# A change to a kernel

A Trainium2 kernel in Tile for eight cores. Each change is traced through the code before it is run; then its result is given, and at the end why.

## The inputs

From the reference program:

~~~python
kernel_name = 'mk_conv_preact_d1_conv_nchw512_483e7f'
_drawn_inputs = setup_float32
def setup_float32(seed: int = 0):
    np.random.seed(seed)
    _w = jnp.asarray
    def _rec_inputs():
        import jax
        import jax.numpy as jnp
        _gk = jax.random.key(0)
        x = -0.0006322 + 1.001 * jax.random.normal(jax.random.fold_in(_gk, 1), (2, 512, 53, 53), jnp.float32)
        return x
    x = _rec_inputs()
    def _L0_conv_setup():
        import jax, jax.numpy as jnp
        import numpy as np
        B, C, H, W = (2, 512, 53, 53)
        N_HEADS = 8
        D_HEAD = C // N_HEADS
        key = jax.random.key(0)
        k1, k2, k3, k4 = jax.random.split(key, 4)
        scale = D_HEAD ** (-0.5)
        return {'x': jax.random.normal(k1, (B, C, H, W), dtype=jnp.float32), 'w_in': jax.random.normal(k2, (3 * C, C), dtype=jnp.float32) * 0.02, 'pos_h': jax.random.normal(k3, (H, D_HEAD), dtype=jnp.float32) * scale, 'pos_w': jax.random.normal(k4, (W, D_HEAD), dtype=jnp.float32) * scale}
    _L0_conv_all = _L0_conv_setup()
    _L0_conv_in = {k: v for k, v in _L0_conv_all.items() if k in ('w_in', 'pos_h', 'pos_w', )}
    del _L0_conv_all
    return {
        "x": x,
        "L0_conv_w_in": _L0_conv_in["w_in"],
        "L0_conv_pos_h": _L0_conv_in["pos_h"],
        "L0_conv_pos_w": _L0_conv_in["pos_w"],
    }
def setup_float32(seed=0):
    import zlib
    import numpy as np
    out = dict(_drawn_inputs(seed))
    spreads = {}
    factors = {'L0_conv_pos_h': 8.0, 'L0_conv_pos_w': 8.0}
    for name, (base, spread) in spreads.items():
        noise = np.random.default_rng([zlib.crc32(name.encode()), seed]).standard_normal(out[name].shape)
        drawn = base * np.exp(spread * noise) if base else spread * noise
        out[name] = jnp.asarray(drawn.astype(out[name].dtype))
    for name, factor in factors.items():
        out[name] = (out[name] * factor).astype(out[name].dtype)
    return out
def setup_inputs():
    return {k: jnp.asarray(v).astype(jnp.bfloat16) for k, v in setup_float32(0).items()}
~~~

## The kernel

This version passes the check below.

~~~python
import concourse.bass as bass
from concourse import mybir
FP32 = mybir.dt.float32
BF16 = mybir.dt.bfloat16
ALU = mybir.AluOpType
ACTF = mybir.ActivationFunctionType
ET = mybir.EngineType
HW = 2809
HWP = 2816
NJ = 22
IB = [(0, 512), (512, 512), (1024, 512), (1536, 512), (2048, 505), (2553, 256)]
CH = [(0, 512), (512, 512), (1024, 512), (1536, 512), (2048, 512), (2560, 256)]
SHIFT = 44.0
DV = 1864
WARM = 6
def input_shard_spec():
    return {"x": ("core_a", None, None, None)}
def kernel(tc, ins, outs):
    nc = tc.nc
    x, w_in, pos_h, pos_w = ins["x"], ins["L0_conv_w_in"], ins["L0_conv_pos_h"], ins["L0_conv_pos_w"]
    out = outs[0]
    pid = nc.partition_id()
    xv = x[:, :, :, :].rearrange("b (t p) h w -> p (b t) (h w)", p=128)
    outv = out[:, :, :, :].rearrange("b (t p) h w -> p (b t) (h w)", p=128)
    hp = pid % 4
    with (
        tc.tile_pool(name="const", bufs=1) as cp,
        tc.tile_pool(name="big", bufs=1) as big,
        tc.tile_pool(name="ptile", bufs=28) as pp,
        tc.tile_pool(name="psum_s", bufs=12) as sp,
        tc.tile_pool(name="fin", bufs=1) as fin,
        tc.tile_pool(name="pss", bufs=2, space=bass.MemoryType.PSUM) as pss,
        tc.tile_pool(name="psb", bufs=1, space=bass.MemoryType.PSUM) as psb,
    ):
        evs = [big.tile([128, 8, n], BF16, name=f"ev{k}") for k, (_, n) in enumerate(IB)]
        r2 = cp.tile([128, 8, 2], FP32, name="r2")
        xt = big.tile([128, 4, HWP], BF16, name="xt")
        xo = big.tile([128, HW], BF16, name="xo")
        wr = big.tile([128, 3, 512], BF16, name="wr")
        ph = cp.tile([53, 2, 64], BF16, name="ph")
        pw = cp.tile([53, 2, 64], BF16, name="pw")
        ident = cp.tile([128, 128], BF16, name="ident")
        gB = cp.tile([128, 128], FP32, name="gB")
        epst = cp.tile([128, 1], FP32, name="epst")
        vaug = big.tile([128, NJ, 2, 64], BF16, name="vaug")
        ones = cp.tile([128, 2, 64], BF16, name="ones")
        wT = big.tile([128, 4, 384], BF16, name="wT")
        wS = big.tile([128, 4, 384], BF16, name="wS")
        embT = big.tile([128, HWP], FP32, name="embT")
        phT = cp.tile([128, 53], FP32, name="phT")
        pwT = cp.tile([128, 53], FP32, name="pwT")
        qT = big.tile([128, HWP], BF16, name="qT")
        kT = big.tile([128, HWP], BF16, name="kT")
        bqv = cp.tile([128, 2], FP32, name="bqv")
        scr = big.tile([128, 1152], BF16, name="scr")
        def B(i, shape, dt, name):
            return psb.tile(shape, dt, name=name, tag=f"b{i}")
        with tc.collective(replica_groups=[list(range(8))], shared_outs=[e[:] for e in evs] + [r2[:]], sems=7) as cc, \
                tc.manual_schedule(engines={ET.PE, ET.DVE, ET.Activation, ET.Pool}):
            nc.scalar.preload_act_table_set("natural_log_exp_and_others")
            nc.scalar.dma_start(out=ph[:], in_=pos_h[:, :].unsqueeze(1).broadcast_to([53, 2, 64]))
            nc.scalar.dma_start(out=pw[:], in_=pos_w[:, :].unsqueeze(1).broadcast_to([53, 2, 64]))
            nc.sync.dma_start(out=xo[:, 0:DV], in_=xv[:, bass.ds(hp, 1), 0:DV])
            nc.sync.dma_start(out=xo[:, DV:HW], in_=xv[:, bass.ds(hp, 1), DV:HW])
            for g in (1, 0, 2):
                nc.sync.dma_start(out=wr[:, g, :], in_=w_in[bass.ds(hp * 128 + g * 512, 128), :])
            nc.sync.dma_start(out=xt[:, :, 0:512], in_=xv[:, :, 0:512])
            nc.vector.memset(ident[:], 1.0)
            nc.vector.memset(gB[:], DV / (16.0 * HW))
            nc.vector.memset(epst[:], 1e-5)
            nc.vector.memset(ones[:], 1.0)
            nc.vector.memset(embT[:, HW:HWP], 0.0)
            nc.gpsimd.affine_select(out=ident[:], in_=ident[:], compare_op=ALU.is_equal, fill=0.0, base=0,
                                    pattern=[[-1, 128]], channel_multiplier=1)
            gBv = gB[:].rearrange("p (a b) -> p a b", b=16)
            nc.gpsimd.affine_select(out=gBv, in_=gBv, compare_op=ALU.is_ge, fill=0.0, base=0,
                                    pattern=[[-16, 8], [0, 16]], channel_multiplier=1)
            nc.gpsimd.affine_select(out=gBv, in_=gBv, compare_op=ALU.is_ge, fill=0.0, base=15,
                                    pattern=[[16, 8], [0, 16]], channel_multiplier=-1)
            nc.gpsimd.affine_select(out=ones[:, 1, :], in_=ones[:, 1, :], compare_op=ALU.is_ge, fill=0.0,
                                    base=HW - 128 * (NJ - 1) - 1, pattern=[[0, 64]], channel_multiplier=-1)
            for i, (src, dst) in enumerate(((ph, phT), (pw, pwT))):
                pt2 = B(i, [128, 1024], BF16, "ptp")
                nc.tensor.transpose(pt2[:, 0:53], src[:].rearrange("p a b -> p (a b)"), ident[0:53, 0:53])
                nc.scalar.activation(dst[:], pt2[:, 0:53], ACTF.Copy, scale=0.125)
            def emb_rows(r0, rn):
                nc.gpsimd.tensor_tensor(
                    out=embT[:, r0 * 53:(r0 + rn) * 53].rearrange("p (a b) -> p a b", b=53),
                    in0=phT[:, r0:r0 + rn].unsqueeze(2).broadcast_to([128, rn, 53]),
                    in1=pwT[:].unsqueeze(1).broadcast_to([128, rn, 53]), op=ALU.add)
            emb_rows(0, 10)
            emb_rows(10, 22)
            bst = cp.tile([128, 4, 6], FP32, name="bst")
            mv = cp.tile([128, 2], FP32, name="mv")
            asum = cp.tile([128, 2], FP32, name="asum")
            gst = cp.tile([128, 2], FP32, name="gst")
            mr = cp.tile([128, 2], FP32, name="mr")
            nv = cp.tile([128, 1], FP32, name="nv")
            rm = cp.tile([128, 4, 2], FP32, name="rm")
            mb = cp.tile([128, 4], BF16, name="mb")
            q4 = DV // 4
            for ci in range(4):
                nc.vector.bn_stats(bst[:, ci, :], xo[:, ci * q4:(ci + 1) * q4])
            nc.scalar.activation(scr[:, 0:HW - DV], xo[:, DV:HW], ACTF.Identity, scale=1.0 / DV, accum_out=asum[:, 0:1])
            nc.scalar.activation(scr[:, 0:HW - DV], xo[:, DV:HW], ACTF.Square, scale=DV ** -0.5, accum_out=asum[:, 1:2])
            nc.vector.bn_aggr(mv[:], bst[:].rearrange("p a b -> p (a b)"))
            nc.vector.scalar_tensor_tensor(out=mv[:, 1:2], in0=mv[:, 0:1], scalar=mv[:, 0:1], in1=mv[:, 1:2],
                                           op0=ALU.mult, op1=ALU.add)
            for c0, cn in ((512, 1024), (1536, HW - 1536)):
                nc.scalar.dma_start(out=xt[:, :, c0:c0 + cn], in_=xv[:, :, c0:c0 + cn])
            wtp = []
            for g in (1, 0, 2):
                pt = B(g, [128, 2, 4, 128], BF16, "wtp")
                for t in range(4):
                    nc.tensor.transpose(pt[:, 0, t, :], wr[:, g, t * 128:(t + 1) * 128], ident[:])
                wtp.append((g, pt))
            gp = B(3, [128, 512], FP32, "gp")
            nc.tensor.matmul(gp[:, 0:2], lhsT=gB[:], rhs=mv[:], start=True, stop=False)
            nc.tensor.matmul(gp[:, 0:2], lhsT=gB[:], rhs=asum[:], start=False, stop=True)
            nc.vector.tensor_copy(gst[:], gp[:, 0:2])
            nc.vector.scalar_tensor_tensor(out=nv[:], in0=gst[:, 0:1], scalar=gst[:, 0:1], in1=gst[:, 1:2],
                                           op0=ALU.mult, op1=ALU.subtract)
            nc.scalar.activation(nv[:], nv[:], ACTF.Ln, scale=-1.0, bias=epst[:])
            nc.scalar.activation(mr[:, 1:2], nv[:], ACTF.Exp, scale=-0.5)
            nc.vector.tensor_copy(mr[:, 0:1], gst[:, 0:1])
            inc = cc.remote_dma_broadcast_einops(r2[:], mr[:], remote_sem=cc.sems[6], repeat="R p f -> S p R f")
            cc.wait_inc(cc.sems[6], inc, acquire=[r2[:]])
            for g, pt in wtp:
                nc.vector.tensor_copy(wT[:, :, g * 128:(g + 1) * 128], pt[:, 0, :, :])
            wu = pss.tile([128, 2, 512], FP32, name="S")
            for _ in range(WARM):
                nc.tensor.matmul(wu[:, 0, :], lhsT=ident[:], rhs=xt[:, 0, 0:512], start=True, stop=True)
            nc.gpsimd.tensor_copy(rm[:], r2[:, bass.ds((pid // 4) * 4, 4), :])
            emb_rows(32, 21)
            nc.gpsimd.memset(xt[:, :, HW:HWP], 0.0)
            for t in range(4):
                if t == 3:
                    nc.scalar.activation(wS[:, t, 0:256], wT[:, t, 0:256], ACTF.Copy, scale=rm[:, t, 1:2])
                else:
                    nc.vector.tensor_scalar(wS[:, t, 0:256], wT[:, t, 0:256], rm[:, t, 1:2], None, op0=ALU.mult)
            nc.vector.tensor_scalar(mb[:], rm[:, :, 0], -1.0, None, op0=ALU.mult)
            nc.scalar.activation(wS[:, 3, 256:384], wT[:, 3, 256:384], ACTF.Copy, scale=rm[:, 3, 1:2])
            def mm_q(qp, c0, cn):
                for t in range(4):
                    nc.tensor.matmul(qp, lhsT=wS[:, t, 0:128], rhs=xt[:, t, c0:c0 + cn], start=(t == 0), stop=(t == 3))
            def mm_k(kp, c0, cn):
                for t in range(4):
                    nc.tensor.matmul(kp, lhsT=wS[:, t, 128:256], rhs=xt[:, t, c0:c0 + cn], start=(t == 0), stop=(t == 3))
            def ev_k(kp, c0, cn):
                nc.vector.scalar_tensor_tensor(out=kT[:, c0:c0 + cn], in0=kp, scalar=8.0, in1=embT[:, c0:c0 + cn],
                                               op0=ALU.mult, op1=ALU.add)
            def bias(bp, col, w0):
                for t in range(4):
                    nc.tensor.matmul(bp[:, 0:1], lhsT=wS[:, t, w0:w0 + 128], rhs=mb[:, t:t + 1], start=(t == 0), stop=(t == 3))
                nc.vector.tensor_copy(bqv[:, col:col + 1], bp[:, 0:1])
            def proj_q(c, b):
                c0, cn = CH[c]
                qp = B(b, [128, 512], FP32, "qp")
                mm_q(qp[:, 0:cn], c0, cn)
                nc.vector.tensor_scalar(qT[:, c0:c0 + cn], qp[:, 0:cn], bqv[:, 0:1], None, op0=ALU.add)
            def proj_k(c, b):
                c0, cn = CH[c]
                kp = B(b, [128, 512], FP32, "kp")
                mm_k(kp[:, 0:cn], c0, cn)
                ev_k(kp[:, 0:cn], c0, cn)
            def proj_v(c, b):
                vp = B(b, [128, 4, 128], FP32, "vp")
                n = min(4, NJ - 4 * c)
                for jj in range(n):
                    j = 4 * c + jj
                    for t in range(4):
                        nc.tensor.matmul(vp[:, jj, :], lhsT=xt[:, t, j * 128:(j + 1) * 128], rhs=wS[:, t, 256:384],
                                         start=(t == 0), stop=(t == 3))
                nc.vector.tensor_copy(vaug[:, c * 4:c * 4 + n, :, :],
                                      vp[:, 0:n, :].rearrange("p a (h d) -> p a h d", h=2))
            steps = []
            for k, (i0, n) in enumerate(IB):
                per = 2 if n == 256 else 1
                for j0 in range(0, NJ, per):
                    steps.append((k, j0, per))
            nst = len(steps)
            def paired(s):
                k, j0, per = steps[s]
                return (j0 // per) % 2 == 1 and j0 < NJ - 2
            Pt, St, acc, lac = {}, {}, {}, {}
            def emit_S(s):
                k, j0, per = steps[s]
                i0, n = IB[k]
                S = pss.tile([128, 2, 512], FP32, name="S")
                for jj in range(per):
                    j = j0 + jj
                    for c in range(2):
                        for h in range(2):
                            o = slice(64 * h, 64 * h + 64)
                            nc.tensor.matmul(S[64 * c:64 * c + 64, h, jj * n:jj * n + n],
                                             lhsT=kT[o, j * 128 + 64 * c:j * 128 + 64 * c + 64],
                                             rhs=qT[o, i0:i0 + n], start=True, stop=True)
                P = pp.tile([128, 2, 512], BF16, name="P")
                nc.scalar.activation(P[:, :, 0:per * n], S[:, :, 0:per * n], ACTF.Exp, bias=-SHIFT)
                Pt[s] = P
            def emit_sum(s):
                k, j0, per = steps[s]
                m = IB[k][1] * per
                t = sp.tile([128, 2, 512], BF16, name="ps")
                nc.vector.tensor_tensor(out=t[:, :, 0:m], in0=Pt[s - 1][:, :, 0:m], in1=Pt[s][:, :, 0:m], op=ALU.add)
                St[s] = t
            def emit_av(s):
                k, j0, per = steps[s]
                n = IB[k][1]
                if j0 == 0:
                    acc[k] = B(2 * (k % 2), [128, 512], FP32, "acc")
                for jj in range(per):
                    j = j0 + jj
                    for h in range(2):
                        nc.tensor.matmul(acc[k][64 * h:64 * h + 64, 0:n], lhsT=vaug[:, j, h, :],
                                         rhs=Pt[s][:, h, jj * n:jj * n + n], start=(j == 0), stop=(j == NJ - 1))
            def emit_l(s):
                k, j0, per = steps[s]
                n = IB[k][1]
                single = not paired(s)
                src = Pt[s] if single else St[s]
                if k not in lac:
                    lac[k] = B(2 * (k % 2) + 1, [128, 512], FP32, "lac")
                    first = True
                else:
                    first = False
                for u in range(per):
                    end = single and j0 + u == NJ - 1
                    for h in range(2):
                        nc.tensor.matmul(lac[k][64 * h:64 * h + 64, 0:n], lhsT=ones[:, 1 if end else 0, :],
                                         rhs=src[:, h, u * n:u * n + n], start=(first and u == 0), stop=end)
            def fin_tasks(k):
                i0, n = IB[k]
                lastb = k == len(IB) - 1
                o = fin.tile([128, 512], FP32, name="o")
                rc = fin.tile([128, 512], FP32, name="rc")
                res = fin.tile([128, 512], BF16, name="res")
                def rec(a, b):
                    nc.vector.reciprocal(rc[:, a:b], lac[k][:, a:b])
                def mul():
                    nc.vector.tensor_tensor(out=o[:, 0:n], in0=acc[k][:, 0:n], in1=rc[:, 0:n], op=ALU.mult)
                def send():
                    eng = nc.vector
                    eng.scalar_tensor_tensor(out=res[:, 0:n], in0=o[:, 0:n], scalar=bqv[:, 1:2], in1=xo[:, i0:i0 + n],
                                             op0=ALU.add, op1=ALU.add)
                    ev = evs[k]
                    inc = cc.remote_dma_broadcast_einops(ev[:], res[:, 0:n], remote_sem=cc.sems[k], repeat="R p f -> S p R f")
                    cc.wait_inc(cc.sems[k], inc, acquire=[ev[:]])
                    nc.sync.dma_start(out=outv[:, :, i0:i0 + n], in_=ev[:])
                if lastb:
                    h = n // 2
                    def rec_last():
                        nc.scalar.activation(rc[:, h:n], lac[k][:, h:n], ACTF.Ln)
                        nc.scalar.activation(rc[:, h:n], rc[:, h:n], ACTF.Exp, scale=-1.0)
                        rec(0, h)
                    return [(0.85, rec_last), (0.35, mul), (0.35, send)]
                t = [(0.45, lambda a=a: rec(a, min(a + 64, n))) for a in range(0, n, 64)]
                return t + [(0.6, mul), (0.6, send)]
            kp = B(0, [128, 512], FP32, "kp")
            mm_k(kp[:, 0:256], 0, 256)
            ev_k(kp[:, 0:256], 0, 256)
            bias(B(3, [128, 512], FP32, "bp"), 0, 0)
            qp = B(1, [128, 512], FP32, "qp")
            mm_q(qp[:, 0:512], 0, 512)
            nc.scalar.activation(qT[:, 256:512], qp[:, 256:512], ACTF.Identity, bias=bqv[:, 0:1])
            nc.vector.tensor_scalar(qT[:, 0:256], qp[:, 0:256], bqv[:, 0:1], None, op0=ALU.add)
            kp = B(2, [128, 512], FP32, "kp")
            mm_k(kp[:, 0:256], 256, 256)
            emit_S(0)
            ev_k(kp[:, 0:256], 256, 256)
            emit_S(1)
            for t in range(3):
                nc.vector.tensor_scalar(wS[:, t, 256:384], wT[:, t, 256:384], rm[:, t, 1:2], None, op0=ALU.mult)
            SC, EX = 0.265, 0.904
            tm = {"pe": 0.0, "dve": 0.0}
            te = {0: EX, 1: 2 * EX}
            vready = {}
            bq = [3, 0, 1, 2]
            cnt = [0]
            cur = [-1]
            def free_bank():
                cnt[0] += 1
                if cur[0] < 0:
                    return bq[(cnt[0] - 1) % 4]
                return 2 * ((cur[0] + 1) % 2) + cnt[0] % 2
            def did(cost):
                tm["pe"] += cost
            def dve(cost, after):
                tm["dve"] = max(tm["dve"], after + 0.15) + cost
                return tm["dve"] + 0.15
            def t_k(c):
                proj_k(c, free_bank())
                did(1.06 * CH[c][1] / 512)
                dve(0.62, tm["pe"])
            def t_q(c):
                proj_q(c, free_bank())
                did(1.06 * CH[c][1] / 512)
                dve(0.66, tm["pe"])
            def t_v(c):
                proj_v(c, free_bank())
                did(1.1)
                vready[c] = dve(0.6, tm["pe"])
            def t_b():
                bias(B(free_bank(), [128, 512], FP32, "bp"), 1, 256)
                did(0.12)
            proj = [(4 * c - 2, 1.06, lambda c=c: t_k(c)) for c in range(1, 6)]
            proj += [(4 * c + 3.5, 1.1, lambda c=c: t_v(c)) for c in range(6)]
            proj += [(22 * c - 3, 1.06, lambda c=c: t_q(c)) for c in range(1, 6)]
            proj += [(27, 0.12, t_b)]
            proj.sort(key=lambda t: t[0])
            avq, lq, finq = [], [], []
            lready = {}
            left = {}
            for s2, (k, j0, per) in enumerate(steps):
                avq.append(s2)
                left[k] = left.get(k, 0) + 1
                if paired(s2) or j0 >= NJ - 2:
                    lq.append(s2)
                    left[k] += 1
            avq.reverse()
            lq.reverse()
            def done(k):
                left[k] -= 1
                if left[k] == 0:
                    finq.extend(fin_tasks(k))
            def acost(s2):
                k, j0, per = steps[s2]
                return 0.265 * per * IB[k][1] / 512
            def try_av(force=False):
                if not avq:
                    return None
                s2 = avq[-1]
                k, j0, per = steps[s2]
                if s2 not in te:
                    return None
                if not force and te[s2] + 0.15 > tm["pe"]:
                    return None
                if any(j // 4 not in vready for j in range(j0, j0 + per)):
                    return None
                if not force and k == 0 and vready[j0 // 4] > tm["pe"]:
                    return None
                return s2
            def try_l(force=False):
                if not lq:
                    return None
                s2 = lq[-1]
                if s2 not in te:
                    return None
                r = lready.get(s2) if paired(s2) else te[s2] + 0.15
                if r is None or (not force and r > tm["pe"]):
                    return None
                return s2
            def run_av():
                s2 = avq.pop()
                cur[0] = max(cur[0], steps[s2][0])
                emit_av(s2)
                did(acost(s2))
                done(steps[s2][0])
            def run_l():
                s2 = lq.pop()
                cur[0] = max(cur[0], steps[s2][0])
                emit_l(s2)
                did(acost(s2))
                done(steps[s2][0])
            def sums(s):
                if s >= 0 and paired(s):
                    emit_sum(s)
                    lready[s] = dve(0.61, te[s])
            def fill(limit, s):
                while True:
                    a, l = try_av(), try_l()
                    if proj and (proj[0][0] <= s + 6 or (a is None and l is None)) and proj[0][0] <= s + 30:
                        if tm["pe"] + proj[0][1] > limit:
                            return
                        proj.pop(0)[2]()
                        continue
                    if a is None and l is None:
                        return
                    if l is not None and (a is None or l <= a):
                        if tm["pe"] + acost(l) > limit:
                            return
                        run_l()
                    else:
                        if tm["pe"] + acost(a) > limit:
                            return
                        run_av()
            for s in range(2, nst):
                sums(s - 2)
                npop = 0
                while finq and npop < 2 and tm["dve"] < te[s - 2] + 0.3:
                    c, fn = finq.pop(0)
                    fn()
                    tm["dve"] = max(tm["dve"], tm["pe"]) + c
                    npop += 1
                while proj and proj[0][0] <= s:
                    proj.pop(0)[2]()
                while avq and avq[-1] <= s - 26:
                    run_av()
                fill(te[s - 1] - SC - 0.2, s)
                emit_S(s)
                k, j0, per = steps[s]
                tm["pe"] = max(tm["pe"], te[s - 2] + 0.12) + SC
                te[s] = max(te[s - 1], tm["pe"] + 0.22) + 0.05 + 0.8333e-3 * 2 * per * IB[k][1]
            sums(nst - 2)
            sums(nst - 1)
            while avq or lq:
                a, l = try_av(True), try_l(True)
                if l is not None and (a is None or l <= a or l <= nst - 2):
                    run_l()
                else:
                    run_av()
            while finq:
                finq.pop(0)[1]()
~~~

## The check

Each version is built for the chip and then run in the instruction-level simulator with its race detector on. The run must end, and the outputs must be finite and agree with the reference within bounds. A version can fail by a data race, a semaphore race, a deadlock, NaN or inf, wrong values, a read of memory that it has not written, or a refusal by the build. The simulator fills memory that was never written with NaN and refuses most reads of bytes that still belong to an earlier tile. Tile gives a tile its slot at its first write; tiles of one tag take their slots in the order in which the code first writes them, while other ready work may be reordered; a deadlock over slots is found when the kernel is built.

## Change 1, to the kernel above

~~~diff
--- before.py
+++ after.py
@@ -12,7 +12,7 @@
 CH = [(0, 512), (512, 512), (1024, 512), (1536, 512), (2048, 512), (2560, 256)]
 SHIFT = 44.0
 DV = 1864
-WARM = 6
+WARM = 8
 def input_shard_spec():
     return {"x": ("core_a", None, None, None)}
 def kernel(tc, ins, outs):
@@ -106,8 +106,6 @@
             nc.vector.bn_aggr(mv[:], bst[:].rearrange("p a b -> p (a b)"))
             nc.vector.scalar_tensor_tensor(out=mv[:, 1:2], in0=mv[:, 0:1], scalar=mv[:, 0:1], in1=mv[:, 1:2],
                                            op0=ALU.mult, op1=ALU.add)
-            for c0, cn in ((512, 1024), (1536, HW - 1536)):
-                nc.scalar.dma_start(out=xt[:, :, c0:c0 + cn], in_=xv[:, :, c0:c0 + cn])
             wtp = []
             for g in (1, 0, 2):
                 pt = B(g, [128, 2, 4, 128], BF16, "wtp")
@@ -123,6 +121,9 @@
             nc.scalar.activation(nv[:], nv[:], ACTF.Ln, scale=-1.0, bias=epst[:])
             nc.scalar.activation(mr[:, 1:2], nv[:], ACTF.Exp, scale=-0.5)
             nc.vector.tensor_copy(mr[:, 0:1], gst[:, 0:1])
+            for c0, cn in ((512, 1024), (1536, HW - 1536)):
+                nc.vector.tensor_copy(xt[:, 0, c0:c0 + 1], gst[:, 0:1])
+                nc.sync.dma_start(out=xt[:, :, c0:c0 + cn], in_=xv[:, :, c0:c0 + cn])
             inc = cc.remote_dma_broadcast_einops(r2[:], mr[:], remote_sem=cc.sems[6], repeat="R p f -> S p R f")
             cc.wait_inc(cc.sems[6], inc, acquire=[r2[:]])
             for g, pt in wtp:
@@ -208,41 +209,54 @@
                 k, j0, per = steps[s]
                 n = IB[k][1]
                 if j0 == 0:
-                    acc[k] = B(2 * (k % 2), [128, 512], FP32, "acc")
+                    acc[k] = [B(r, [128, 512], FP32, "acc") for r in range(2)]
                 for jj in range(per):
                     j = j0 + jj
-                    for h in range(2):
-                        nc.tensor.matmul(acc[k][64 * h:64 * h + 64, 0:n], lhsT=vaug[:, j, h, :],
-                                         rhs=Pt[s][:, h, jj * n:jj * n + n], start=(j == 0), stop=(j == NJ - 1))
+                    for r in range(2):
+                        rr = slice(64 * r, 64 * r + 64)
+                        for h in range(2):
+                            nc.tensor.matmul(acc[k][r][64 * h:64 * h + 64, 0:n], lhsT=vaug[rr, j, h, :],
+                                             rhs=Pt[s][rr, h, jj * n:jj * n + n], start=(j == 0), stop=(j == NJ - 1))
             def emit_l(s):
                 k, j0, per = steps[s]
                 n = IB[k][1]
                 single = not paired(s)
                 src = Pt[s] if single else St[s]
                 if k not in lac:
-                    lac[k] = B(2 * (k % 2) + 1, [128, 512], FP32, "lac")
+                    lac[k] = [B(2 + r, [128, 512], FP32, "lac") for r in range(2)]
                     first = True
                 else:
                     first = False
                 for u in range(per):
                     end = single and j0 + u == NJ - 1
-                    for h in range(2):
-                        nc.tensor.matmul(lac[k][64 * h:64 * h + 64, 0:n], lhsT=ones[:, 1 if end else 0, :],
-                                         rhs=src[:, h, u * n:u * n + n], start=(first and u == 0), stop=end)
+                    for r in range(2):
+                        rr = slice(64 * r, 64 * r + 64)
+                        for h in range(2):
+                            nc.tensor.matmul(lac[k][r][64 * h:64 * h + 64, 0:n], lhsT=ones[rr, 1 if end else 0, :],
+                                             rhs=src[rr, h, u * n:u * n + n], start=(first and u == 0), stop=end)
+            fo, fl = {}, {}
+            def join(dst, two, k, eng):
+                n = IB[k][1]
+                t = fin.tile([128, 512], FP32, name=dst)
+                if eng is nc.scalar:
+                    yield 0.0, lambda: nc.scalar.copy(t[:, 0:n], two[0][:, 0:n])
+                else:
+                    yield 0.6, lambda: nc.vector.tensor_copy(t[:, 0:n], two[0][:, 0:n])
+                yield 0.6, lambda: nc.vector.tensor_tensor(out=t[:, 0:n], in0=two[1][:, 0:n], in1=t[:, 0:n], op=ALU.add)
+                (fo if dst == "o" else fl)[k] = t
             def fin_tasks(k):
                 i0, n = IB[k]
                 lastb = k == len(IB) - 1
-                o = fin.tile([128, 512], FP32, name="o")
+                o, ls = fo[k], fl[k]
                 rc = fin.tile([128, 512], FP32, name="rc")
-                res = fin.tile([128, 512], BF16, name="res")
+                res = fin.tile([128, 512], BF16, name="res", bufs=2)
                 def rec(a, b):
-                    nc.vector.reciprocal(rc[:, a:b], lac[k][:, a:b])
+                    nc.vector.reciprocal(rc[:, a:b], ls[:, a:b])
                 def mul():
-                    nc.vector.tensor_tensor(out=o[:, 0:n], in0=acc[k][:, 0:n], in1=rc[:, 0:n], op=ALU.mult)
+                    nc.vector.tensor_tensor(out=o[:, 0:n], in0=o[:, 0:n], in1=rc[:, 0:n], op=ALU.mult)
                 def send():
-                    eng = nc.vector
-                    eng.scalar_tensor_tensor(out=res[:, 0:n], in0=o[:, 0:n], scalar=bqv[:, 1:2], in1=xo[:, i0:i0 + n],
-                                             op0=ALU.add, op1=ALU.add)
+                    nc.vector.scalar_tensor_tensor(out=res[:, 0:n], in0=o[:, 0:n], scalar=bqv[:, 1:2], in1=xo[:, i0:i0 + n],
+                                                   op0=ALU.add, op1=ALU.add)
                     ev = evs[k]
                     inc = cc.remote_dma_broadcast_einops(ev[:], res[:, 0:n], remote_sem=cc.sems[k], repeat="R p f -> S p R f")
                     cc.wait_inc(cc.sems[k], inc, acquire=[ev[:]])
@@ -250,7 +264,7 @@
                 if lastb:
                     h = n // 2
                     def rec_last():
-                        nc.scalar.activation(rc[:, h:n], lac[k][:, h:n], ACTF.Ln)
+                        nc.scalar.activation(rc[:, h:n], ls[:, h:n], ACTF.Ln)
                         nc.scalar.activation(rc[:, h:n], rc[:, h:n], ACTF.Exp, scale=-1.0)
                         rec(0, h)
                     return [(0.85, rec_last), (0.35, mul), (0.35, send)]
@@ -277,12 +291,9 @@
             vready = {}
             bq = [3, 0, 1, 2]
             cnt = [0]
-            cur = [-1]
             def free_bank():
                 cnt[0] += 1
-                if cur[0] < 0:
-                    return bq[(cnt[0] - 1) % 4]
-                return 2 * ((cur[0] + 1) % 2) + cnt[0] % 2
+                return bq[(cnt[0] - 1) % 4]
             def did(cost):
                 tm["pe"] += cost
             def dve(cost, after):
@@ -305,24 +316,34 @@
                 did(0.12)
             proj = [(4 * c - 2, 1.06, lambda c=c: t_k(c)) for c in range(1, 6)]
             proj += [(4 * c + 3.5, 1.1, lambda c=c: t_v(c)) for c in range(6)]
-            proj += [(22 * c - 3, 1.06, lambda c=c: t_q(c)) for c in range(1, 6)]
-            proj += [(27, 0.12, t_b)]
+            proj += [(19, 1.06, lambda: t_q(1)), (20, 0.12, t_b)]
             proj.sort(key=lambda t: t[0])
             avq, lq, finq = [], [], []
             lready = {}
-            left = {}
+            nav, nl = {}, {}
             for s2, (k, j0, per) in enumerate(steps):
                 avq.append(s2)
-                left[k] = left.get(k, 0) + 1
+                nav[k] = nav.get(k, 0) + 1
                 if paired(s2) or j0 >= NJ - 2:
                     lq.append(s2)
-                    left[k] += 1
+                    nl[k] = nl.get(k, 0) + 1
             avq.reverse()
             lq.reverse()
-            def done(k):
-                left[k] -= 1
-                if left[k] == 0:
+            afree = [0.0]
+            lfree = [0.0]
+            def done(k, cntr, free, dst, two):
+                cntr[k] -= 1
+                if cntr[k]:
+                    return
+                lastb = k == len(IB) - 1
+                for c, fn in list(join(dst, two, k, nc.scalar if lastb else nc.vector)):
+                    fn()
+                    free[0] = dve(c, tm["pe"])
+                if nav[k] == 0 and nl[k] == 0:
                     finq.extend(fin_tasks(k))
+                    if k + 2 < len(IB):
+                        t_q(k + 2)
+                        afree[0] = lfree[0] = tm["dve"] + 0.15
             def acost(s2):
                 k, j0, per = steps[s2]
                 return 0.265 * per * IB[k][1] / 512
@@ -337,7 +358,9 @@
                     return None
                 if any(j // 4 not in vready for j in range(j0, j0 + per)):
                     return None
-                if not force and k == 0 and vready[j0 // 4] > tm["pe"]:
+                if not force and ((k == 0 and vready[j0 // 4] > tm["pe"]) or (j0 == 0 and afree[0] > tm["pe"])):
+                    return None
+                if j0 == 0 and (proj or (k > 0 and nl[k - 1])):
                     return None
                 return s2
             def try_l(force=False):
@@ -346,22 +369,25 @@
                 s2 = lq[-1]
                 if s2 not in te:
                     return None
+                k = steps[s2][0]
+                if k not in lac and (proj or (k > 0 and nav[k - 1]) or (not force and lfree[0] > tm["pe"])):
+                    return None
                 r = lready.get(s2) if paired(s2) else te[s2] + 0.15
                 if r is None or (not force and r > tm["pe"]):
                     return None
                 return s2
             def run_av():
                 s2 = avq.pop()
-                cur[0] = max(cur[0], steps[s2][0])
                 emit_av(s2)
                 did(acost(s2))
-                done(steps[s2][0])
+                k = steps[s2][0]
+                done(k, nav, afree, "o", acc[k])
             def run_l():
                 s2 = lq.pop()
-                cur[0] = max(cur[0], steps[s2][0])
                 emit_l(s2)
                 did(acost(s2))
-                done(steps[s2][0])
+                k = steps[s2][0]
+                done(k, nl, lfree, "ls", lac[k])
             def sums(s):
                 if s >= 0 and paired(s):
                     emit_sum(s)
@@ -369,7 +395,7 @@
             def fill(limit, s):
                 while True:
                     a, l = try_av(), try_l()
-                    if proj and (proj[0][0] <= s + 6 or (a is None and l is None)) and proj[0][0] <= s + 30:
+                    if proj and True:
                         if tm["pe"] + proj[0][1] > limit:
                             return
                         proj.pop(0)[2]()
@@ -395,7 +421,10 @@
                 while proj and proj[0][0] <= s:
                     proj.pop(0)[2]()
                 while avq and avq[-1] <= s - 26:
-                    run_av()
+                    if try_av(True) is None:
+                        run_l()
+                    else:
+                        run_av()
                 fill(te[s - 1] - SC - 0.2, s)
                 emit_S(s)
                 k, j0, per = steps[s]
~~~

### Trace

1. Hunks, in order.
- `WARM` 6 to 8: two more warm-up matmuls into `wu` (tag S).
- Two loads of `xt` columns 512..2808 move from the scalar queue to sync, after `mr`; each follows a one-column vector copy of `gst` into `xt[:, 0, c0]`.
- `emit_av`, `emit_l`: contraction split in two 64-row halves; `acc[k]` is tags b0, b1 and `lac[k]` is b2, b3.
- New `join` copies and adds two banks into SBUF tiles "o" and "ls" of pool `fin` (bufs=1); `fin_tasks` reads `fo[k]`, `fl[k]`; `res` gets bufs=2.
- `free_bank` always cycles 3, 0, 1, 2; `cur` goes.
- q chunks 2..5 leave `proj`; `done` calls `t_q(k + 2)`.
- `nav`, `nl`, `afree`, `lfree` gate `try_av`, `try_l`; `done` emits the joins at once.
- `fill` runs `proj` first always; the s-26 loop may run an l.

2. Warm-up and loads. Is the dummy column left in `xt`? The copy writes `xt[:, 0, 512]` and `xt[:, 0, 1536]`; the DMA rewrites 512..1535 and 1536..2808 in all four t. Both are accesses to one tile, so the write-after-write is tracked. The warm-ups read columns 0..511, loaded earlier. `gst[:, 0:1]` is fp32 [128,1] in SBUF, legal for VectorE. Closed.

3. Half-row matmuls. `vaug[rr, j, h, :]` is [64, 64] and `Pt[s][rr, h, ...]` is [64, n], both starting at partition 0 or 64; output partitions 64h. Do two row tiles meet in one bank? `acc[k][r]` has its own tile per r, and so has `lac[k][r]`; the Trainium skill, PSUM page, puts a collision between row tiles of one bank, and here each bank sees one row tile. `start` falls once per bank and column half: j==0, or first l with u==0. `ones[rr, 1, :]` still masks partitions above 120. Sum of halves equals the old sum. Closed.

4. Bank reuse. Can `t_q(k+2)` take a bank of a live accumulator? `acc[k+1]` starts only if `nl[k]` is 0, and `lac[k+1]` only if `nav[k]` is 0; the call that brings both to zero emits joins, then `t_q`. So q takes its bank after the joins of k in code and before the accumulators of k+1. `proj` must be empty before `acc[0]` and `lac[0]`. Closed.

5. Is q chunk 2 written before `emit_S(44)`? At s=2, k1 is forced at its key 2: pe=1.06, then S gives 1.325, te[2]=2.711. In fill the room from a caught-up state is 1.806-0.465-0.385=0.956, less than 1.06, so projections go mostly by deadline: keys 2, 3.5, 6, 7.5, ... 23.5. The last goes at s=24. After that each step has about 0.903-0.265=0.638, or 2.4 items of 0.265. Block 0 has 22 av and 12 l, 34 items, 14 to 15 steps: done near s=39, before 44. Middle block: 34 items, 1.06 for q and a join stall come to about 19 steps, so block 1 ends near 58 (needed by 66), block 2 near 78 (by 88), block 3 near 97 (by 110). Chunk 5 is in time. Closed by estimate with several steps of margin.

6. P and sums. `P` has 28 slots; av up to s-26 is forced before `emit_S(s)`. `ps` has 12 slots; by s=39 eighteen sums are emitted and all ten of block 0 consumed, so eight are live. Closed.

7. Space. `big` is about 112,770 bytes, P 57,344, ps 24,576, `fin` now o, ls, rc 6,144 plus two `res` 2,048 = 8,192, const about 2.4 KiB: about 205,300 of the roughly 212,992 bytes the SBUF page gives. It fits.

8. Slots of "o" and "ls", bufs=1. The join of block k+1 first writes the tile whose slot block k holds. Block k's slot for "o" is released after `mul` and `send` of k, which sit in `finq`. Are they always emitted before the join of k+1? For blocks 1..4 about 19 steps lie between, and pops go on in the main loop. For block 5 the joins fall in the closing loop
`while avq or lq:` which never pops `finq`; `while finq:` comes after it. So everything of block 4 must be popped by s=120.

9. Count. Block 4 is steps 88..109, block 5 is 110..120 (nst=121). `done(4)` needs av 109, with `te[109] + 0.15 <= tm["pe"]`. In fill of s=110 the limit is te[109]-0.465, so it cannot run; s=111 is the earliest. `fin_tasks(4)` yields, for n=505, eight `rec` (0, 64, ..., 448), `mul` and `send`: ten entries, in that order. Pops are possible for s=112..120 at most, two per step, if `tm["dve"] < te[s - 2] + 0.3`.

10. Which steps can pop? `sums(s - 2)` runs first. In block 5, `(j0 // per) % 2 == 1 and j0 < NJ - 2` holds for j0 = 2, 6, 10, 14, 18, steps 111, 113, 115, 117, 119. Then at s=113, 115, 117, 119 dve is at least te[s-2]+0.15+0.61, above 0.3: no pop. At s=112: the o join at the earliest `done(4)` starts from pe >= te[109]+0.415, so dve >= te[109]+0.415+0.15+1.2=te[109]+1.765, while te[110] is at most about te[109]+0.93. That is about te[110]+0.83: no pop. There remain 114, 116, 118, 120, at most two each: eight. Ten are queued, so at least `mul(4)` and `send(4)` stay. By the usual values (dve at -0.143, plus 0.45 = 0.307) it is one per such step, about four in all, and some `rec(4)` stay too. A later `done(4)`, as step 5 suggests (near 115), leaves more.

11. Follow it. In the closing loop the last av of block 5 calls `done`, and `join` emits, with `nc.scalar`, `nc.scalar.copy(t[:, 0:n], two[0][:, 0:n])` into a new "o". It needs the slot of o(4), whose release needs `mul(4)` and `send(4)` on VectorE. The next emitted line is the VectorE add `in1=t[:, 0:n]`, which waits for that copy. `manual_schedule(engines={..., ET.DVE, ...})` keeps VectorE in code order, so `mul(4)`, written later, stands behind the add. Copy waits for `mul(4)`, `mul(4)` for the add, the add for the copy: a cycle. If the pool took its tag from the variable `t` instead of `name`, "o" and "ls" would share one slot and the cycle would come in block 0.

12. Remaining places: the semaphores `cc.sems[k]` keep one send each. `res` with two slots only eases. `list(join(...))` binds t and two per call, and `fo[k]`, `fl[k]` are set before `fin_tasks(k)`. No further fault.

13. Weighing: numerics, banks and q order close. The slot cycle on "o" between blocks 4 and 5 follows from the emission order alone, not from run-time timing, and holds on every schedule that keeps VectorE in code order. The forecast is a deadlock over slots, found at the build.

Verdict before the run: it deadlocks (chance of passing: 6 in 100).

### Result

The version deadlocked.

~~~text
concourse.bass_interp.DeadlockException: Deadlock detected!
Tile ls_2367 (needed by I-2368, InstTensorCopy from kernel.py::242) is waiting for a slot of tag 'ls' (without tag= or offset=, a tile's tag is its name) of pool 'fin' (bufs=1); all of that tag's slots are held by ls_2111.
If the tiles on a line above must be live at the same time, raise bufs= for their tag or give some of them another tag.
Core 0, ins I-2369, InstTensorTensor from kernel.py::245 deadlocked waiting for instruction I-2368, InstTensorCopy from kernel.py::242 to complete in instruction I-2369
Core 0, ins I-2379, InstTensorCopy from kernel.py::242 deadlocked waiting for instruction I-2368, InstTensorCopy from kernel.py::242 to start in instruction I-2379
Core 0, ins I-2380, InstTensorTensor from kernel.py::245 deadlocked waiting for instruction I-2379, InstTensorCopy from kernel.py::242 to complete in instruction I-2380
Core 0, ins I-2380, InstTensorTensor from kernel.py::245 deadlocked waiting for instruction I-2369, InstTensorTensor from kernel.py::245 to start in instruction I-2380
Core 0, ins I-2383, InstReciprocal from kernel.py::254 deadlocked waiting for instruction I-2380, InstTensorTensor from kernel.py::245 to start in instruction I-2383
Core 0, ins I-2384, InstReciprocal from kernel.py::254 deadlocked waiting for instruction I-2383, InstReciprocal from kernel.py::254 to start in instruction I-2384
Core 0, ins I-2385, InstReciprocal from kernel.py::254 deadlocked waiting for instruction I-2384, InstReciprocal from kernel.py::254 to start in instruction I-2385
Core 0, ins I-2388, InstTensorTensor from kernel.py::256 d
~~~

## Trying a fix

Steps 8 to 11 found it, on "ls" before "o": ls_2367 needs ls_2111's slot, the ScalarE copy I-2368 feeds the add I-2369, and `rec` entries such as I-2383 follow on VectorE. Emptying `finq` before a join covers both tags without SBUF; the message is cut.

~~~diff
--- before.py
+++ after.py
@@ -337,4 +337,6 @@
                     return
                 lastb = k == len(IB) - 1
+                while finq:
+                    finq.pop(0)[1]()
                 for c, fn in list(join(dst, two, k, nc.scalar if lastb else nc.vector)):
                     fn()
~~~

Every join now follows the last reader of the previous block's "o" and "ls" in VectorE order, since the gates queue `fin_tasks(4)` before either join of block 5. No tile or byte is added, and `rc` and `res` keep their order. The remaining risk is a fault hidden behind the deadlock, chiefly q chunk 2 emitted later than `emit_S(44)`; the estimate leaves about five steps, so a pass is likely. Chance of passing: 88 in 100.

The patched version passed the check.

The pass confirms that the build no longer stops on the slots, and that the q order and the values hold; the patched version was not run on a chip. The patch cures the fault. It gives up some freedom of order: `send(4)` too now precedes the `ls` join of block 5, which only needs the reciprocals ahead of it. Popping `finq` inside `while avq or lq:` is another place to mend, if it is emptied there before the joins of block 5.

## Why change 1 failed

A slot is freed only after the last reader of its tile, and an engine kept in code order cannot reach a reader written behind the instruction that waits. The first half comes from Tile's handling of slots, the second from `manual_schedule` in the code. Before the change, `mul` and `rec` read the PSUM banks directly, and both `o` and `rc` were written from inside `finq`, so each block's readers preceded the next block's writer.

On a chip. The build stops while the instructions are being ordered, so no program exists and nothing reaches a chip.

The trace in hindsight. Steps 8 to 11 decided it: one slot, ten queued entries, a closing loop that pops none, and VectorE in code order.

Step 13, "The slot cycle on "o"", names the second tag. At equal index the closing loop runs the l first, so the `ls` join comes before the `o` join. Step 10's "some `rec(4)` stay too" already held the needed fact.

Step 10, "pe >= te[109]+0.415", is slightly high: 0.15 + 0.265*505/512 = 0.411, which makes dve te[109]+1.761. The refusal to pop at s=112 is unaffected.

Step 11's doubt about tags is settled: the message says a tile's tag is its name. The pass of the patched version agrees with step 5, which put the q chunks in time.

To carry over. When the tiles of a tag are written at once while their readers sit in a deferred queue, check at every block, the last included, whether the write that needs an occupied slot, or an instruction that waits for that write, stands ahead of those readers on an engine kept in code order.
